# A change to a kernel

A Trainium2 kernel in raw Bass. Each change is traced through the code before it is run; then its result is given, and at the end why.

## The inputs

From the reference program:

~~~python
kernel_name = 'mk_vit_tower_d1_tok_img2048_r4_af148f'
~~~

The reference program's inputs, by name, type and shape:

~~~text
x: float32 [8, 256, 64, 2]
L0_tok_log_dt: float32 [256]
L0_tok_log_w_real: float32 [256, 64]
L0_tok_w_imag: float32 [256, 64]
L0_attn_w_q: float32 [512, 2048]
L0_attn_w_k: float32 [512, 512]
L0_attn_w_v: float32 [512, 512]
L0_attn_w_o: float32 [2048, 512]
L0_ffn_select_weight: float32 [8, 512, 8]
L0_ffn_select_mean_diff: float32 [8, 512]
L0_ffn_imp_center: float32 [8]
L0_ffn_imp_slope: float32 [8]
L0_ffn_lora_update: float32 [8, 512, 8]
L0_ffn_lora_degen: float32 [8, 512, 8]
L0_ffn_bias_w: float32 [8, 512]
L0_ffn_debias_w: float32 [8, 512]
~~~

## The kernel

This version passes the check below. Parts that the changes do not touch are left out, as marked.

~~~python
from contextlib import ExitStack
import numpy as np
import concourse.bass as bass
from concourse import mybir
F32 = mybir.dt.float32
F32R = mybir.dt.float32r
I32 = mybir.dt.int32
ALU = mybir.AluOpType
ACT = mybir.ActivationFunctionType
AX = mybir.AxisListType
P = 128
NB = 8
S = 256
D = 512
NS = 64
NH, NKV, HD = 16, 4, 128
NG = NKV
QH = NH // NKV
KC = D // P
TT = S // P
WC = HD + 2 * HD + QH * HD
# ... lines 22 to 30 left out
EPS = 1e-5
# ... lines 32 to 34 left out
C_COS, C_SIN, C_MASK, C_ID, C_L, C_RANK, C_ONES, C_QUARTER, C_POW, C_EPS = 0, 256, 512, 768, 896, 920, 928, 1056, 1057, 1059
C_ALL = 1061
# ... lines 37 to 53 left out
NCK = KC + QH
# ... lines 55 to 68 left out
def steps(engine, body, unrolled=()):
    for g in range(NG):
        for lo, hi in [(b, b + 1) for b in range(RUNS[g][0][0], NB)] if g in unrolled else RUNS[g]:
# ... lines 72 to 76 left out
def w_width(g):
    return WC if g % 2 == 0 else WC - HD
# ... lines 79 to 92 left out
def tower(nc, mix_c, mix_s, log_dt, log_wr, w_im, w_qkv, w_o, w_gate, w_gmul, w_upd, centers, slopes, consts, out):
# ... lines 94 to 96 left out
    with top:
        def sem(name):
            return top.enter_context(nc.semaphore(name))
# ... lines 100 to 102 left out
        banks = [quad[:, k, :] for k in range(4)]
        pair = top.enter_context(nc.psum_tensor("bank_pair", [P, 2, 512], F32))
        banks += [pair[:, k, :] for k in range(2)]
        banks += [top.enter_context(nc.psum_tensor(f"bank{k}", [P, 512], F32)) for k in range(6, 8)]
# ... lines 107 to 111 left out
        wk = sb("w_hi", [P, KC, WC], F32R)
        wl = sb("w_lo", [P, KC, WC], F32R)
        raw = sb("raw", [P, 2, WC])
        cst = sb("cst", [P, C_ALL])
# ... lines 116 to 118 left out
        ident = cst[:, C_ID:C_ID + P]
# ... lines 120 to 196 left out
            late_sets[k]["xn"] = sb(f"late_xn{k}", [P, TT, D], F32, late)[:]
        mt_both = sb("mt_both", [MC, 2 * S], F32, late)
        late.close()
        xt_h = sb("xt_hi", [P, NB, KC, S], F32R)
        xt_l = sb("xt_lo", [P, NB, KC, S], F32R)
        woh = sb("wo_hi", [P, QH, D], F32R)
        wol = sb("wo_lo", [P, QH, D], F32R)
# ... lines 204 to 216 left out
        xn = norm_mem[:, 0:TT * D].rearrange("p (t d) -> p t d", t=TT)
        xnt = norm_mem[:, TT * D:2 * TT * D].rearrange("p (k s) -> p k s", k=KC)
        stats = sb("stats", [P, TT, 6])
# ... lines 220 to 222 left out
        norm_sets = [carve(sb("norm_set", [P, SET])[:])] + late_sets
        norm_sets[0]["xn"] = xn
        late_fifth["mv"], late_fifth["rstd"] = norm_sets[0]["mv"], norm_sets[0]["rstd"]
        def norm_set(m):
            return norm_sets[m - (2 * NB - 4)] if isinstance(m, int) and m > 2 * NB - 4 else norm_sets[0]
# ... lines 228 to 234 left out
        def raw_chunk(n):
            width = w_width(n // NCK) if n % NCK < KC else D
            k = raw_slot(n)
            if k >= 4:
                return raw_more[:, k - 4, 0:width]
            return raw[:, k, 0:width] if k < 2 else norm_mem[:, (k - 2) * WC:(k - 2) * WC + width]
        def dve_splits(n):
            return n >= NCK and n % NCK == KC - 1
        def wait_split(engine, n):
            by_dve = sum(dve_splits(m) for m in range(n + 1))
            engine.wait_ge(w_lo, n + 1 - by_dve)
# ... lines 246 to 251 left out
        cst_in, par_in, mix_in, gate_in = sem("cst_in"), sem("par_in"), sem("mix_in"), sem("gate_in")
        raw_in = [sem(f"raw_in{k}") for k in range(6)]
        w_hi, w_lo, w_lo_dve = sem("w_hi_done"), sem("w_lo_done"), sem("w_lo_dve_done")
        chain, nrm_parts, nrm_sum = sem("dve_chain"), sem("nrm_parts"), sem("nrm_sum")
        mag_ready, ang_ready, trig_ready = sem("mag_ready"), sem("angles_ready"), sem("trig_ready")
        abs_done, v_done, u_done, rot_done = sem("abs_done"), sem("v_table"), sem("u_table"), sem("rotated_v")
        wim_in, d_poles, pa_pool, pool_prod, p_mag, p_prod, pa_done, pb_done = (
            sem("wim_in"), sem("d_of_poles"), sem("pa_of_pool"), sem("pool_products"), sem("p_times_mag"), sem("p_products"), sem("pa_ready"), sem("pb_ready"))
        left_ready, t2_done = sem("left_ready"), sem("t2_done")
        b_ready, edges, g1_ready, g2_ready, mixed, evac, xd_out = (
            sem("b_ready"), sem("b_edges"), sem("g1_ready"), sem("g2_ready"), sem("mixed_ready"), sem("evacuated"),
            [sem("xd_out0"), sem("xd_out1")])
        x_first, x_second, x_third, x_rest = sem("x_first"), sem("x_second"), sem("x_third"), sem("x_rest")
        tile_var, tile_eps, tile_rstd, tile_xn = (
            sem("last_tile_var"), sem("last_tile_eps"), sem("last_tile_rstd"), sem("last_tile_xn"))
# ... lines 267 to 272 stand in the diff
        xt_ready, xt_hi, xt_lo = sem("xt_ready"), sem("xt_hi_done"), sem("xt_lo_done")
        proj, swapped, kq_cos, rot_sin, kq_rot, kq_hi, kq_lo = (
            sem("proj_ready"), sem("swapped"), sem("kq_cos"), sem("rot_sin"), sem("kq_rotated"), sem("kq_hi_done"),
            sem("kq_lo_done"))
        s_ready, s_masked, p_exp, r_ready, p_norm = (
            sem("scores_ready"), sem("scores_masked"), sem("p_exp"), sem("rinv_ready"), sem("p_norm"))
        tr_ready, pt_hi, pt_lo = sem("tr_ready"), sem("pt_hi_done"), sem("pt_lo_done")
        v_ready, v_hi, v_lo = sem("v_ready"), sem("v_hi_done"), sem("v_lo_done")
        v_next_done, v_stored, v_loaded, ffn_in = sem("v_next_done"), sem("v_stored"), sem("v_loaded"), sem("ffn_in")
        pv_ready, ot_hi, ot_lo = sem("pv_ready"), sem("ot_hi_done"), sem("ot_lo_done")
        o_ready, x_added = sem("o_ready"), sem("x_added")
        f_ready, f_read, gate, e_ready, m_ready = (
            sem("f_ready"), sem("f_read"), sem("gate_chain"), sem("gate_exp"), sem("m_ready"))
        xn_scaled, xn_added, x7_added = sem("xn_scaled"), sem("xn_added"), sem("last_xn_added")
        mt_ready, mt_done, d_ready, out_ready, stored = (
            sem("mt_ready"), sem("mt_done"), sem("d_ready"), sem("out_ready"), sem("stored"))
        block = top.enter_context(nc.Block())
        def half_rows(hh):
            return slice(hh * NS, (hh + 1) * NS)
        def tokens_of(hh, t):
            first = hh * P + t * NS
            return slice(first, first + NS)
        def store_half(engine, bb, t, hh):
# ... lines 296 to 305 stand in the diff
            return bank[:].rearrange("p (h t c) -> p h t c", t=TT, c=P // 2)
        def v_of(half):
            return banks[0].rearrange("p (t c) -> p t c", t=TT)[:, :, half * HD:(half + 1) * HD]
        def d_turn(bb):
            return 2 * NB - 3 - bb if isinstance(bb, int) and bb >= NB - 2 else bb
        def wait_apart(engine, signal, value, slot):
            engine.wait_ge(signal, value)
            if signal in (ln_var, early_var, r_ready, gate):
                nc.gpsimd.tensor_tensor(spare[:, slot:slot + 1], cst[0:1, 0:1], cst[0:1, 0:1], ALU.add)
            else:
                nc.vector.tensor_copy(spare[:, slot:slot + 1], cst[0:1, 0:1])
        @block.sync
        def _(sp):
            sp.dma_start(lg[:, 0, :], log_dt.rearrange("(hh h) -> hh h", hh=2).unsqueeze(1).to_broadcast(
                [2, NS, P])).then_inc(par_in, 16)
            sp.dma_start(wim[:], w_im).then_inc(wim_in, 16)
            sp.dma_start(cst[:], consts).then_inc(cst_in, 16)
            def load_raw(n):
                g, k = divmod(n, NCK)
# ... lines 325 to 330 stand in the diff
                    sp.dma_start(raw_chunk(n)[:, 0:WC - HD], w_qkv[g, k]).then_inc(raw_in[raw_slot(n)], 16)
                    if g % 2 == 0:
                        sp.dma_start(raw_chunk(n)[:, WC - HD:WC], w_qkv[g + 1, k, :, HD:2 * HD]).then_inc(
                            raw_in[raw_slot(n)], 16)
                else:
                    sp.dma_start(raw_chunk(n), w_o[g, k - KC]).then_inc(raw_in[raw_slot(n)], 16)
            for n in range(KC):
                load_raw(n)
            for hh in range(2):
                rows, cols = slice(hh * NS, (hh + 1) * NS), slice(hh * P, (hh + 1) * P)
                sp.dma_start(cre[rows].rearrange("p q e -> p (q e)"),
                             mix_c[0:NS, cols, :].rearrange("p h c -> p (h c)")).then_inc(mix_in, 16)
                for r in range(2):
                    sp.dma_start(cim[rows, :, r, :],
                                 mix_s[0:NS, cols, :].rearrange("p (q h) c -> p q (h c)", q=NQ)).then_inc(mix_in, 16)
            sp.dma_start(fw_mix[:], w_gate).then_inc(gate_in, 16)
            sp.dma_start(dbs[:], w_gmul).then_inc(gate_in, 16)
            sp.dma_start(ctr[:], centers.unsqueeze(0).to_broadcast([P, NE])).then_inc(gate_in, 16)
            sp.dma_start(slp[:], slopes.unsqueeze(0).to_broadcast([P, NE])).then_inc(gate_in, 16)
            rows = x_dram.rearrange("(hh q m t) c (a j) -> q hh (t c a) m j", hh=2, q=NQ, t=2, j=64)
            def store_mixed(q, s, evacuated):
                sp.wait_ge(evac, evacuated)
                for hh in range(2):
                    sp.dma_start(rows[q, hh], st[s][:, hh, :, :]).then_inc(xd_out[s], 16)
            def load_tokens(t, b, done):
                for hh in range(2):
                    sp.dma_start(x[half_rows(hh), t, b, :], x_dram[tokens_of(hh, t), b, :]).then_inc(done, 16)
            with sp.Fori(0, NQ // 4) as it:
                for s in range(2):
                    store_mixed(it * 2 + s, s, it * 2 + (s + 1))
# ... lines 361 to 367 stand in the diff
            store_mixed(NQ - 1, 1, NQ)
            for s in range(2):
                sp.wait_ge(xd_out[s], 16 * 2 * (NQ // 2))
            load_tokens(1, 0, x_first)
            load_tokens(1, 1, x_second)
            load_tokens(1, 2, x_third)
            load_raw(KC)
            load_raw(KC + 1)
            for b in range(3, NB):
                load_tokens(1, b, x_rest)
            later = v_next[:].rearrange("p t d -> p (t d)")
            def store_v(g, b):
                sp.wait_ge(v_next_done, (g // 2) * NB + b + 1)
                sp.dma_start(v_dram[b], later).then_inc(v_stored, 16)
            def load_v(g, b):
                sp.wait_ge(v_stored, 16 * (g // 2 + 1) * NB)
                if b:
                    sp.wait_ge(v_lo, g * NB + b)
                sp.dma_start(later, v_dram[b]).then_inc(v_loaded, 16)
            def load_ffn():
                wait_split(sp, NCK * NG - QH)
                sp.dma_start(fw[:], w_gate).then_inc(ffn_in, 16)
                wait_split(sp, NCK * NG - QH + 1)
                sp.dma_start(dw[:], w_upd).then_inc(ffn_in, 16)
# ... lines 392 to 421 left out
            def store_tile(bb, t, counted, halves=range(2)):
                sp.wait_ge(out_ready, counted)
                for hh in halves:
                    store_half(sp, bb, t, hh)
            with sp.Fori(0, NB - 2) as bb:
# ... lines 427 to 430 left out
                    store_tile(bb, t, 2 * (NB - 2 + k) + t + 1, (0,))
            sp.wait_ge(stored, 16 * 2 * NB * TT)
        @block.gpsimd
        def _(pool):
# ... lines 435 to 445 stand in the diff
                    grid(g2[s][:]),
                    cim[:, q].rearrange("p r (h c) -> p (r h) c", c=NB).unsqueeze(3).to_broadcast([P, 2 * QH8, NB, LE]),
                    pb[:, q].rearrange("p r (h a) -> p (r h) a", a=LE).unsqueeze(2).to_broadcast([P, 2 * QH8, NB, LE]),
# ... lines 449 to 460 left out
            nc.gpsimd.tensor_tensor(nrm[:], nrm[:], wsq[:], ALU.add).then_inc(nrm_parts, 1)
# ... lines 462 to 479 left out
            nc.gpsimd.tensor_tensor(pa[:, second, 0, :], pq[2][:], pq[3][:], ALU.add).then_inc(pa_pool, 1)
# ... lines 481 to 484 left out
            for hh in range(2):
                if hh:
                    pool.wait_ge(pb_done, 2)
                with pool.Fori(hh * NQ // 4 or 1, (hh + 1) * NQ // 4) as it:
                    for s in range(2):
                        pool.wait_ge(mixed, it * 2 + (s - 1))
                        chunk(it * 2 + s, s)
            pool.wait_ge(pw_done, KC)
# ... lines 493 to 510 stand in the diff
                pool.wait_ge(ln_var, m + 1)
                nc.gpsimd.tensor_tensor(rstd, norm_set(m)["mv"][:, :, 1], cst[:, C_EPS:C_EPS + TT], ALU.add).then_inc(ln_pool, 1)
                pool.wait_ge(ln_pool, m + 1)
                nc.gpsimd.tensor_tensor(rstd, rstd, cst[:, C_POW:C_POW + TT], ALU.pow).then_inc(ln_rstd, 1)
            def rotate_sin(s, j):
                view, table, _, _ = rope_view(j)
                pool.wait_ge(swapped, s * 3 + (j + 1))
                nc.gpsimd.tensor_tensor(view(sw), view(sw), table(sinT), ALU.mult).then_inc(rot_sin, 1)
            def kq_rest(s, j):
                _, _, part, flat = rope_view(j)
                pool.wait_ge(kq_hi, s * 3 + (j + 1))
                nc.gpsimd.tensor_tensor(flat(kl), part(kq), flat(kh).bitcast(F32), ALU.subtract).then_inc(kq_lo, 1)
            def rotate(s):
                for j in range(3):
# ... lines 525 to 537 stand in the diff
                normed = mem["xn"]
                wait_apart(pool, gate, bb * GATE + GATE, 8)
                for t in range(TT):
                    nc.gpsimd.tensor_scalar(normed[:, t, :], normed[:, t, :], mem["one_minus"][:, t:t + 1], 1.0, ALU.mult,
                                            ALU.mult).then_inc(xn_scaled, 1)
                for t in range(TT):
                    pool.wait_ge(xn_scaled, bb * 2 + (t + 1))
                    nc.gpsimd.tensor_tensor(x[:, t, bb, :], x[:, t, bb, :], normed[:, t, :], ALU.add).then_inc(xn_added, 1)
            def normalise_probs(i):
                for j in range(QH):
                    if j % 2 == 0:
                        wait_apart(pool, r_ready, i * 2 + (j // 2 + 1), 6 + j // 2)
                    for t, cols in ((0, slice(0, P)), (1, slice(P, 3 * P))):
                        last = nc.gpsimd.tensor_scalar(sm[:, j, cols], sm[:, j, cols], rinv[:, 2 * j + t:2 * j + t + 1],
                                                       1.0, ALU.mult, ALU.mult)
                    last.then_inc(p_norm, 1)
            def step(g, b, at):
                i = b + 8 * g
                if needs_norm1(g, at):
                    norm(b + 3)
# ... lines 558 to 560 left out
                    add_normed(b - 2)
                if needs_norm2(g, at):
                    norm(b + (NB - 1))
                if g < NG - 1 and at == NB - 2:
# ... lines 565 to 570 stand in the diff
            rotate_sin(1, 0)
            for n in (KC, KC + 1):
                split_lo(n)
# ... lines 574 to 581 stand in the diff
                split_lo(k)
            steps(pool, step)
            def add_scaled(bb, t):
                pool.wait_ge(xn_scaled, bb * 2 + (t + 1))
                nc.gpsimd.tensor_tensor(x[:, t, bb, :], x[:, t, bb, :], norm_set(NB + bb)["xn"][:, t, :],
                                        ALU.add).then_inc(xn_added, 1)
            normalise_probs(NG * NB - 1)
            norm(2 * NB - 2)
            for t in range(TT):
                mem = norm_set(2 * NB - 1)
                rstd = mem["rstd"][:, t:t + 1]
                pool.wait_ge(tile_var, t + 1)
                nc.gpsimd.tensor_tensor(rstd, mem["mv"][:, t, 1:2], cst[:, C_EPS:C_EPS + 1], ALU.add).then_inc(tile_eps, 1)
                pool.wait_ge(tile_eps, t + 1)
                nc.gpsimd.tensor_tensor(rstd, rstd, cst[:, C_POW:C_POW + 1], ALU.pow).then_inc(tile_rstd, 1)
# ... lines 597 to 602 left out
        def _(act):
            def split_hi(n):
# ... lines 605 to 607 left out
                nc.scalar.activation(dst, raw_chunk(n), ACT.Copy).then_inc(w_hi, 1)
# ... lines 609 to 619 left out
            def trig(k, dst):
# ... lines 621 to 626 left out
                nc.scalar.activation(dst[:, :, 0, :], a, ACT.Sin, scale=-UNIT[k],
                                     bias=cst[:, C_QUARTER:C_QUARTER + 1]).then_inc(trig_ready, 1)
# ... lines 629 to 631 left out
            nc.scalar.activation(cos1[:], rnd[:, 0, :, 1], ACT.Sin, scale=-TWO_PI,
                                 bias=cst[:, C_QUARTER:C_QUARTER + 1]).then_inc(trig_ready, 1)
# ... lines 634 to 639 left out
            nc.scalar.activation(vrot[:, :, 1, :], vtab[:, :, 0, :], ACT.Copy).then_inc(rot_done, 1)
            def lefts(q, s):
                nc.scalar.activation(left[s].rearrange("p (r d e) -> p r d e", r=2, d=2),
                                     utab[:, q].unsqueeze(2).to_broadcast([P, 2, 2, 64]), ACT.Copy)
                nc.scalar.activation(left_c[s], cre[:, q, :], ACT.Copy).then_inc(left_ready, 1)
            def turn_p(k):
# ... lines 646 to 650 left out
                nc.scalar.activation(pb[:, qs, 1, :], pa[:, qs, 0, :], ACT.Copy, scale=-1.0).then_inc(pb_done, 1)
            def edge(q, s):
                grid = bt[s][:].rearrange("p r h (i j) -> p (r h) i j", i=LE)
                nc.scalar.activation(grid[:, :, 0, :], vtab[:, q].rearrange("p r (h j) -> p (r h) j", j=LE), ACT.Copy)
                nc.scalar.activation(grid[:, :, 1:LE, 0], utab[:, q].rearrange("p r (h i) -> p (r h) i", i=LE)[:, :, 1:LE],
                                     ACT.Copy).then_inc(edges, 1)
# ... lines 657 to 675 left out
            for lo, hi in ((1, TURN_AT), (TURN_AT, NQ // 2 - 1)):
                if lo == TURN_AT:
                    turn_p(1)
                with act.Fori(lo, hi) as it:
# ... lines 680 to 687 left out
            for s in range(2):
                act.wait_ge(mixed, NQ - 1 + s)
                act.wait_ge(xd_out[s], (NQ // 2 - 1) * 32)
                evacuate(NQ - 2 + s, s)
# ... lines 692 to 702 stand in the diff
                    nc.scalar.activation(xt_h[:, b, 2 * q:2 * q + 2, :].rearrange("p k s -> p (k s)"),
                                         banks[5 + q][:], ACT.Copy).then_inc(xt_hi, 1)
            def xt2(bb, first_bank=5):
                for q in range(2):
                    act.wait_ge(xt_ready, bb * 2 + (2 * NB + q + 1))
                    nc.scalar.activation(xnt[:, 2 * q:2 * q + 2, :].rearrange("p k s -> p (k s)"),
                                         banks[first_bank + q][:], ACT.Copy).then_inc(xt_hi, 1)
            def swap(s, parts=range(3), keys=7):
                for j in parts:
# ... lines 712 to 717 left out
                    nc.scalar.activation(view(sw)[64:128], src[0:64], ACT.Copy).then_inc(swapped, 1)
            def round_kq(s, parts=range(3)):
                for j in parts:
# ... lines 721 to 724 left out
                    nc.scalar.activation(flat(kh), part(kq), ACT.Copy).then_inc(kq_hi, 1)
            def round_v(g, b):
                if g % 2 == 0:
                    act.wait_ge(v_ready, b + ((g // 2) * NB + 1))
                    nc.scalar.activation(vh[:], v_of(0), ACT.Copy).then_inc(v_hi, 1)
                else:
                    act.wait_ge(v_loaded, b * 16 + 16 * ((g // 2) * NB + 1))
                    nc.scalar.activation(vh[:], v_next[:], ACT.Copy).then_inc(v_hi, 1)
            def keep_next_v(g, b):
                if g % 2 == 0:
# ... lines 735 to 737 left out
                    if g and isinstance(b, int) and b == 0:
                        act.wait_ge(v_lo, g * NB)
                    nc.scalar.activation(v_next[:], v_of(1), ACT.Copy).then_inc(v_next_done, 1)
            for q in range(2):
# ... lines 742 to 748 stand in the diff
            round_kq(0, (1,))
            split_hi(KC + 1)
            round_kq(0, (2,))
            round_v(0, 0)
            keep_next_v(0, 0)
            swap(1, (0,))
            def gate_exp(bb, mem=None):
                act.wait_ge(gate, bb * GATE + GATE_Z)
                z = (mem or norm_set(NB + bb))["z"]
                nc.scalar.activation(z, z, ACT.Exp, scale=-1.0).then_inc(e_ready, 1)
            def mt_evac(bb):
                act.wait_ge(mt_ready, bb + 1)
                nc.scalar.activation(mt[:], banks[7][0:MC, 0:S], ACT.Copy).then_inc(mt_done, 1)
# ... lines 762 to 769 left out
            def round_probs(i):
                for j in range(3):
                    act.wait_ge(tr_ready, i * 3 + (j + 1))
                    nc.scalar.activation(pth[:, j, :], banks[5 + j][:], ACT.Copy).then_inc(pt_hi, 1)
            def round_attn(i, first_bank=1):
                for j in range(2):
                    act.wait_ge(pv_ready, i * 2 + (j + 1))
                    nc.scalar.activation(by_rows(oth, j), natural(banks[first_bank + j]), ACT.Copy).then_inc(ot_hi, 1)
            def step(g, b, at):
# ... lines 779 to 792 left out
                if g < NG - 1 and at == NB - 2:
                    act.wait_ge(proj, (8 * (g + 1)) * 3)
                    for k in range(KC):
                        split_hi((g + 1) * NCK + k)
                if at == 0:
                    act.wait_ge(o_ready, 8 * g * 2)
                    for k in range(KC, NCK):
                        split_hi(g * NCK + k)
                keep_next_v(*after)
                round_attn(i)
                round_v(*after)
                if needs_ffn(g, at):
                    mt_evac(b - 2)
            exponents(0)
# ... lines 807 to 815 stand in the diff
            round_v(0, 1)
            for k in range(KC + 2, NCK):
                split_hi(k)
            steps(act, step)
# ... lines 820 to 822 left out
            round_probs(last)
            round_attn(last, 0)
            def scale_normed(bb):
                mem = norm_set(NB + bb)
                act.wait_ge(gate, bb * GATE + GATE_KEEP)
                for t in range(TT):
                    nc.scalar.activation(mem["xn"][:, t, :], mem["xn"][:, t, :], ACT.Copy,
# ... lines 830 to 834 left out
            for t in range(TT):
                act.wait_ge(xt_ready, 2 * (2 * NB - 1) + t + 1)
                nc.scalar.activation(xnt[:, :, t * P:(t + 1) * P], banks[3 + t][:].rearrange("p (k s) -> p k s", k=KC),
                                     ACT.Copy).then_inc(xt_hi, 1)
# ... lines 839 to 841 left out
            for k in (1, 0):
                act.wait_ge(mt_ready, NB - k)
                nc.scalar.activation(mt_both[:, k * S:(k + 1) * S], banks[1 + 6 * k][0:MC, 0:S], ACT.Copy).then_inc(mt_done, 1)
# ... lines 845 to 849 left out
        def _(dve):
# ... lines 851 to 881 left out
            def reduce_angles(k, src):
                step = ROUND / LE ** k
                link(v.tensor_scalar(flat(rnd[:, k]), flat(src), step, step, ALU.add, ALU.subtract))
                v.tensor_tensor(flat(ang[:, k]), flat(src), flat(rnd[:, k]), ALU.subtract).then_inc(ang_ready, 1)
# ... lines 886 to 955 left out
            def sum_b(s, n):
                dve.wait_ge(t2_done, n + 1)
                v.tensor_tensor(inside(s), tmp_grid, inside(s), ALU.add).then_inc(b_ready, 1)
# ... lines 959 to 988 left out
            def norm_stat(src, t):
                v.bn_stats(stats[:, t, :], src(t)).then_inc(ln_st, 1)
            def norm_collect(m):
                wait_apart(dve, ln_st, m * 2 + 2, 4)
                for t in range(TT):
                    last = v.bn_aggr(norm_set(m)["mv"][:, t, :], stats[:, t, :])
                last.then_inc(ln_var, 1)
            def norm_stats(src, m):
                for t in range(TT):
                    norm_stat(src, t)
                norm_collect(m)
            def norm_apply(src, m, second=False):
                mem = norm_set(m)
                dve.wait_ge(ln_rstd, m + 1)
                if second and isinstance(m, int) and m == NB:
                    wait_split(dve, NCK * NG - 1)
                elif second and mem is norm_sets[0]:
                    dve.wait_ge(xn_added, m * 2 - 2 * NB)
                if not isinstance(m, int) or m:
                    dve.wait_ge(xt_ready, m * 2)
                for t in range(TT):
                    last = v.tensor_scalar(mem["xn"][:, t, :], src(t), mem["mv"][:, t, 0:1], mem["rstd"][:, t:t + 1],
                                           ALU.subtract, ALU.mult)
                last.then_inc(xn_ready, 1)
            def tokens(b):
                return lambda t: x[:, t, b, :]
            def xt_rest(b):
                for q in range(2):
                    dve.wait_ge(xt_hi, b * 2 + (q + 1))
                    v.tensor_tensor(xt_l[:, b, 2 * q:2 * q + 2, :].rearrange("p k s -> p (k s)"), banks[5 + q][:],
                                    xt_h[:, b, 2 * q:2 * q + 2, :].rearrange("p k s -> p (k s)").bitcast(F32),
                                    ALU.subtract).then_inc(xt_lo, 1)
            def rope(s, j, keys=7):
                view, table, _, _ = rope_view(j)
                src = banks[keys][:, 0:S] if j == 0 else banks[j][:].rearrange("p (h s) -> p h s", h=2)
                dve.wait_ge(swapped, s * 3 + (j + 1))
                v.tensor_tensor(view(kq), src, table(cosT), ALU.mult).then_inc(kq_cos, 1)
            def rope_add(s, j):
                view, _, _, _ = rope_view(j)
                dve.wait_ge(rot_sin, s * 3 + (j + 1))
                dve.wait_ge(kq_cos, s * 3 + (j + 1))
                v.tensor_tensor(view(kq), view(kq), view(sw), ALU.add).then_inc(kq_rot, 1)
            def v_rest(g, s):
# ... lines 1032 to 1065 stand in the diff
                v.tensor_tensor(flat(kl), part(kq), flat(kh).bitcast(F32), ALU.subtract).then_inc(kq_lo, 1)
            rope(0, 0)
            dve.wait_ge(x_third, 64)
# ... lines 1069 to 1075 stand in the diff
            kq_rest(0, 1)
            rope_add(0, 2)
            kq_rest(0, 2)
            def add_output(i, b, tiles=range(TT), first_bank=3):
                for t in tiles:
                    dve.wait_ge(o_ready, i * 2 + (t + 1))
                    v.tensor_tensor(x[:, t, b, :], banks[first_bank + t][:], x[:, t, b, :], ALU.add).then_inc(x_added, 1)
            def gate_read(bb, bank=0):
                dve.wait_ge(cw_done, 1)
                dve.wait_ge(f_ready, bb + 1)
                read_gates(norm_set(NB + bb), banks[bank][:].rearrange("p (t c) -> p t c", t=TT), TT)
            def read_gates(mem, f, tiles):
                v.tensor_tensor(mem["gu"], f[:, :, 0:64], cw[:, 0:64].unsqueeze(1).to_broadcast([P, tiles, 64]), ALU.subtract)
                v.scalar_tensor_tensor(mem["score"], f[:, :, 64:72], -2.0,
                                       cw[:, 64:72].unsqueeze(1).to_broadcast([P, tiles, NE]), ALU.mult, ALU.add)
                v.tensor_tensor(mem["gm"], f[:, :, 72:FC], cw[:, 72:FC].unsqueeze(1).to_broadcast([P, tiles, 64]),
                                ALU.subtract).then_inc(f_read, 1)
# ... lines 1093 to 1106 left out
                then(v.tensor_tensor(ssq, mem["rstd"], mem["rstd"], ALU.mult))
                v.tensor_reduce(z, gu.rearrange("p t (n s) -> p t n s", n=NE), AX.X, ALU.add)
                then(v.scalar_tensor_tensor(ssq, mem["mv"][:, :, 1], float(D), ssq, ALU.mult, ALU.mult))
# ... lines 1110 to 1128 left out
            def gate_choice(bb, mem=None, tiles=TT):
                mem, n = mem or norm_set(NB + bb), [GATE_KEEP]
                then = gate_link(bb, n)
                z, rank, mm, best, first = mem["z"], mem["rank"], mem["mm"], mem["best"], mem["first"]
# ... lines 1133 to 1142 left out
            def finish(bb, in_banks=(5, 6), tiles=range(TT)):
                mem = norm_set(NB + bb)
                last_batch = isinstance(bb, int) and bb == NB - 1
                for t in tiles:
# ... lines 1147 to 1151 left out
                    v.scalar_tensor_tensor(x[:, t, bb, :], banks[in_banks[t]][:], mem["best"][:, t:t + 1],
                                           x[:, t, bb, :], ALU.mult, ALU.add).then_inc(out_ready, 1)
            def attn_rest(i, j, first_bank=1):
                dve.wait_ge(ot_hi, i * 2 + (j + 1))
                v.tensor_tensor(by_rows(otl, j), natural(banks[first_bank + j]), by_rows(oth, j).bitcast(F32),
                                ALU.subtract).then_inc(ot_lo, 1)
# ... lines 1158 to 1174 left out
            def probs_rest(i):
                for j in range(3):
                    dve.wait_ge(pt_hi, i * 3 + (j + 1))
                    v.tensor_tensor(ptl[:, j, :], banks[5 + j][:], pth[:, j, :].bitcast(F32),
                                    ALU.subtract).then_inc(pt_lo, 1)
            def step(g, b, at):
# ... lines 1181 to 1206 left out
                if g < NG - 1 and at == NB - 2:
                    n = (g + 1) * NCK + KC - 1
                    dve.wait_ge(w_hi, n + 1)
                    cols = slice(0, w_width(g + 1))
                    v.tensor_tensor(wl[:, KC - 1, cols], raw_chunk(n), wk[:, KC - 1, cols].bitcast(F32),
                                    ALU.subtract).then_inc(w_lo_dve, 1)
                add_output(i - 1, (b - 1) if at else NB - 1, (1,))
                if needs_norm2(g, at):
                    wait_apart(dve, x_added, i * 2, 5)
                    norm_stats(tokens(b - 1), b + (NB - 1))
# ... lines 1217 to 1220 left out
            norm_apply(tokens(2), 2)
            reciprocals(0, (1,))
            rope(1, 0)
            rope(1, 1)
# ... lines 1225 to 1235 stand in the diff
            last = NG * NB - 1
            masked_scores(last)
            reciprocals(last, (0,))
            norm_apply(tokens(NB - 3), 2 * NB - 3, second=True)
# ... lines 1240 to 1243 left out
            norm_stat(tokens(NB - 2), 0)
# ... lines 1245 to 1247 left out
            norm_stat(tokens(NB - 2), 1)
# ... lines 1249 to 1255 left out
            def last_stats(t):
                dve.wait_ge(x_added, 2 * last + t + 1)
                norm_stat(tokens(NB - 1), t)
                wait_apart(dve, ln_st, 2 * (2 * NB - 1) + t + 1, 4)
                v.bn_aggr(norm_set(2 * NB - 1)["mv"][:, t, :], stats[:, t, :]).then_inc(tile_var, 1)
            def last_apply(t):
                mem = norm_set(2 * NB - 1)
                dve.wait_ge(tile_rstd, t + 1)
                v.tensor_scalar(mem["xn"][:, t, :], x[:, t, NB - 1, :], mem["mv"][:, t, 0:1], mem["rstd"][:, t:t + 1],
                                ALU.subtract, ALU.mult).then_inc(tile_xn, 1)
# ... lines 1266 to 1280 left out
            for t in range(TT):
                v.scalar_tensor_tensor(x[:, t, NB - 1, :], mem["xn"][:, t, :], mem["one_minus"][:, t:t + 1],
                                       x[:, t, NB - 1, :], ALU.mult, ALU.add).then_inc(x7_added, 1)
# ... lines 1284 to 1287 left out
        def _(pe):
# ... lines 1289 to 1330 left out
                    chunk(s)
            pe.wait_ge(pw_done, KC)
            for k in range(KC):
                last = mmul(banks[7][:, 0:FC], ones[:], pw[:, k, 0:FC], start=k == 0, stop=k == KC - 1)
# ... lines 1335 to 1348 stand in the diff
                for q in range(2):
                    for k in range(2):
                        for t in range(TT):
                            col = (2 * q + k) * P
# ... lines 1353 to 1356 left out
                            last = nc.tensor.transpose(dst, normed[:, t, col:col + P], ident)
                    last.then_inc(xt_ready, 1)
            def w_parts(b, first):
                cols = slice(first, first + HD)
                return [(wk[:, k, cols], wl[:, k, cols], xt_h[:, b, k, :], xt_l[:, b, k, :]) for k in range(KC)]
# ... lines 1362 to 1367 left out
            def project_v(g, b):
                pair = lambda w, k: w[:, k, HD:].rearrange("p (n c) -> p n c", c=HD)[:, 0:6:5, :]
                for t in range(TT):
                    rows = slice(t * P, (t + 1) * P)
                    last = split_product(banks[0][:, t * 2 * HD:(t + 1) * 2 * HD].rearrange("p (n c) -> p n c", c=HD),
                                         [(xt_h[:, b, k, rows], xt_l[:, b, k, rows], pair(wk, k), pair(wl, k))
                                          for k in range(KC)])
                last.then_inc(v_ready, 1)
            def project(s, g, b, between):
# ... lines 1377 to 1380 left out
                project_q(g, b, 0)
                between()
                pe.wait_ge(ot_lo, s * 2 - 2)
                project_q(g, b, 1)
# ... lines 1385 to 1390 stand in the diff
                    last = mmul(banks[bank][:, t * S:t * S + FC], xnt[:, k, t * P:(t + 1) * P], fw[:, k, :],
                                start=k == 0, stop=k == KC - 1)
                return last
            def gate_product(bb, bank=0):
                gate_tile(0, bank)
                gate_tile(1, bank).then_inc(f_ready, 1)
            def mm_rows(bb, bank=7):
                for t in range(TT):
                    last = nc.tensor.transpose(banks[bank][0:MC, t * P:(t + 1) * P], norm_set(NB + bb)["mm"][:, t, :], ident)
# ... lines 1400 to 1403 left out
            def update_tile(rows, bank):
                mmul(banks[bank][:], rows, dw[:], start=True, stop=True).then_inc(d_ready, 1)
# ... lines 1406 to 1417 left out
            def first_tokens(b):
                pe.wait_ge(xn_ready, b + 1)
                pe.wait_ge(xt_lo, 2 * b)
                transpose_tokens(b)
            pe.wait_ge(cw_done, 1)
            pe.wait_ge(xn_ready, 1)
            half_transposes(1, (7, 3), xt_ready)
            keep_warm(1)
            wait_split(pe, KC - 2)
            pe.wait_ge(early_lo, 2)
            pe.wait_ge(xt_lo, 2)
            pe.wait_ge(cw_done, 1)
            first_keys, parts = banks[key_bank(0, 0)][:, 0:S], w_parts(0, 0)
            split_product(first_keys, parts[:KC - 1], stop=False)
# ... lines 1432 to 1438 stand in the diff
            pe.wait_ge(swapped, 1)
            pe.wait_ge(kq_cos, 1)
            project_k(0, 1)
            def scores(i, first=False, no_output=False):
                pe.wait_ge(kq_lo, i * 3 + 2)
                for j in range(QH):
                    if j == 0 and not (first or no_output):
                        pe.wait_ge(x_added, i * 2 - 2)
                    if j == 2:
                        pe.wait_ge(kq_lo, i * 3 + 3)
                        if not first:
                            pe.wait_ge(pt_lo, i * 3)
                    bank = banks[3 + j]
                    mmul(bank[:, 0:P], kq[:, 1 + j, 0:P], kq[:, 0, 0:P], start=True, stop=True, skip_group_check=True)
                    qs = slice(S + j * P, S + (j + 1) * P)
                    split_product(bank[:, P:3 * P], [(kh[:, qs], kl[:, qs], kh[:, 0:S], kl[:, 0:S])]).then_inc(s_ready, 1)
# ... lines 1455 to 1465 left out
            def attend(i, first_bank=1):
                pe.wait_ge(pt_lo, i * 3 + 3)
                pe.wait_ge(v_lo, i + 1)
                for j in range(2):
                    split_product(banks[first_bank + j][:], [(vh[:, 0, :], vl[:, 0, :], pth[:, j, :], ptl[:, j, :])], stop=False)
                    second = banks[first_bank + j][:].rearrange("p (h s) -> p h s", h=2)[:, :, P:S]
                    cols = slice(j * S, (j + 1) * S)
# ... lines 1473 to 1475 left out
            def step(g, b, at):
                i = b + 8 * g
                scores(i, no_output=g == 0 and at == 1)
                def between():
                    if needs_xt(g, at):
                        pe.wait_ge(xn_ready, b + 3)
                        pe.wait_ge(s_masked, i * 4 + 4)
                        transpose_tokens(b + 2)
                    if needs_ffn(g, at):
                        pe.wait_ge(xn_ready, b + (NB - 1))
# ... lines 1486 to 1492 left out
                def gate_part():
                    if at == 2:
                        pe.wait_ge(ffn_in, 32)
                    pe.wait_ge(xt_hi, b * 2 + (2 * NB - 2))
# ... lines 1497 to 1499 left out
                if g == 0 and at < NB - 1:
                    pe.wait_ge(xt_lo, b * 2 + 4)
                if at == NB - 1:
                    wait_split(pe, (g + 1) * NCK + KC - 1)
# ... lines 1504 to 1602 left out
def kernel(x, L0_tok_log_dt, L0_tok_log_w_real, L0_tok_w_imag, L0_attn_w_q, L0_attn_w_k, L0_attn_w_v, L0_attn_w_o,
# ... lines 1604 to 1611 left out
    wk = a(L0_attn_w_k).reshape(KC, P, NG, HD).transpose(2, 0, 1, 3)
# ... lines 1613 to 1642 left out
~~~

## The check

Each version is built for the chip and then run in the instruction-level simulator with its race detector on. The run must end, and the outputs must be finite and agree with the reference within bounds. A version can fail by a data race, a semaphore race, a deadlock, NaN or inf, wrong values, a read of memory that it has not written, or a refusal by the build. The simulator fills memory that was never written with NaN and refuses most reads of bytes that still belong to an earlier tile. The race detector takes semaphore waits and drains, with what follows from them, as order. Queue order serves between TensorE's matmuls and transposes, except in the row-tile case below; on another engine it does not order a compute instruction's write after an earlier compute instruction's read, whatever the distance. It also counts as data races, when nothing orders them, two engines on one PSUM bank and 32-partition quadrant, reads included; two matmuls from different row tiles of one tiling mode into one bank and quadrant; and two Pool instructions in which different Q7 cores both read or both write the same 16 partitions, the cores being counted from each operand's start partition. A wait on an engine's compute instruction covers its earlier compute instructions. Most reads of SBUF or PSUM bytes last written under another tensor's name are refused, padding included.

## Change 1, to the kernel above

~~~diff
--- before.py
+++ after.py
@@ -267,6 +267,7 @@
         early_var, early_pool, early_rstd, early_xn, early_xt, early_hi, early_lo, x_early = (
             sem("early_var"), sem("early_pool"), sem("early_rstd"), sem("early_xn"), sem("early_xt"), sem("early_hi"),
             sem("early_lo"), sem("x_early"))
+        x_early2, w_lo_wide = sem("x_early_second"), sem("w_lo_wide_done")
         pw_done, cw_mm, cw_done = sem("pw_done"), sem("cw_mm"), sem("cw_done")
         ln_st, ln_var, ln_pool, ln_rstd, xn_ready = (
             sem("ln_stats"), sem("ln_var"), sem("ln_pool"), sem("ln_rstd"), sem("xn_ready"))
@@ -296,10 +297,10 @@
             engine.dma_start(out[bb, tokens_of(hh, t), :], x[half_rows(hh), t, bb, :]).then_inc(stored, 16)
         def columns_of(tile, t):
             return tile.rearrange("p (hh t c) -> p t hh c", hh=2, t=TT)[:, t]
-        def columns_of_pair(tile, q, t):
-            return tile[:, 0, 2 * q:2 * q + 2, :].rearrange("p k (hh t c) -> p k t hh c", hh=2, t=TT)[:, :, t]
-        def pair_of(bank):
-            return banks[bank][:, 0:S].rearrange("p (k hh c) -> p k hh c", k=2, hh=2)
+        def columns_of_pair(tile, q, t, b=0):
+            return tile[:, b, 2 * q:2 * q + 2, :].rearrange("p k (hh t c) -> p k t hh c", hh=2, t=TT)[:, :, t]
+        def pair_of(bank, first=0):
+            return banks[bank][:, first:first + S].rearrange("p (k hh c) -> p k hh c", k=2, hh=2)
         def by_rows(tile, j):
             return tile[:].rearrange("p t h (hh c) -> p (h hh) t c", hh=2)[:, 4 * j:4 * j + 4]
         def natural(bank):
@@ -325,6 +326,8 @@
                 before = [m for m in range(n) if raw_slot(m) == raw_slot(n)]
                 if before:
                     wait_split(sp, before[-1])
+                    if before[-1] // NCK == 2 and before[-1] % NCK < KC:
+                        sp.wait_ge(w_lo_wide, KC - 1)
                 elif n >= NCK:
                     sp.wait_ge(xt_ready, 2 * NB)
                 if k < KC:
@@ -361,7 +364,7 @@
             for s in range(2):
                 sp.wait_ge(xd_out[s], 16 * 2 * (NQ // 4))
             load_tokens(0, 0, x_early)
-            for b, done in ((1, x_second), (2, x_third), (3, x_rest), (4, x_rest), (5, x_rest), (6, x_rest), (7, x_rest)):
+            for b, done in ((1, x_early2), (2, x_third), (3, x_rest), (4, x_rest), (5, x_rest), (6, x_rest), (7, x_rest)):
                 q = NQ // 2 + b - 1
                 store_mixed(q, q % 2, q + 1)
                 load_tokens(0, b, done)
@@ -435,11 +438,16 @@
             def split_lo(n):
                 k = n % NCK
                 pool.wait_ge(w_hi, n + 1)
+                cols = slice(0, w_width(n // NCK) if n < NCK else WC - HD)
                 if k < KC:
-                    hi, lo = wk[:, k, 0:w_width(n // NCK)], wl[:, k, 0:w_width(n // NCK)]
+                    hi, lo, exact = wk[:, k, cols], wl[:, k, cols], raw_chunk(n)[:, cols]
                 else:
-                    hi, lo = woh[:, k - KC, :], wol[:, k - KC, :]
-                nc.gpsimd.tensor_tensor(lo, raw_chunk(n), hi.bitcast(F32), ALU.subtract).then_inc(w_lo, 1)
+                    hi, lo, exact = woh[:, k - KC, :], wol[:, k - KC, :], raw_chunk(n)
+                nc.gpsimd.tensor_tensor(lo, exact, hi.bitcast(F32), ALU.subtract).then_inc(w_lo, 1)
+            def split_wide(n):
+                k, cols = n % NCK, slice(WC - HD, WC)
+                nc.gpsimd.tensor_tensor(wl[:, k, cols], raw_chunk(n)[:, cols], wk[:, k, cols].bitcast(F32),
+                                        ALU.subtract).then_inc(w_lo_wide, 1)
             def chunk(q, s):
                 grid = lambda t: t.rearrange("p r h (c a) -> p (r h) c a", c=NB)
                 nc.gpsimd.tensor_tensor(
@@ -493,18 +501,18 @@
             def early_norm():
                 mv, rstd = norm_set(0)["mv"], norm_set(0)["rstd"]
                 wait_apart(pool, early_var, 1, 8)
-                nc.gpsimd.tensor_scalar(rstd[:, 0:1], mv[:, 0, 1:2], EPS, 1.0, ALU.add, ALU.mult).then_inc(early_pool, 1)
+                nc.gpsimd.tensor_tensor(rstd, mv[:, :, 1], cst[:, C_EPS:C_EPS + TT], ALU.add).then_inc(early_pool, 1)
                 pool.wait_ge(early_pool, 1)
-                nc.gpsimd.tensor_tensor(rstd[:, 0:1], rstd[:, 0:1], cst[:, C_POW:C_POW + 1], ALU.pow).then_inc(early_rstd, 1)
+                nc.gpsimd.tensor_tensor(rstd, rstd, cst[:, C_POW:C_POW + TT], ALU.pow).then_inc(early_rstd, 1)
             split_lo(0)
             early_norm()
             for n in range(1, KC - 1):
                 split_lo(n)
-            def second_norm():
-                mv, rstd = norm_set(0)["mv"], norm_set(0)["rstd"]
-                pool.wait_ge(ln_var, 1)
+            def second_norm(m):
+                mv, rstd = norm_set(m)["mv"], norm_set(m)["rstd"]
+                pool.wait_ge(ln_var, m + 1)
                 nc.gpsimd.tensor_tensor(rstd[:, 1:2], mv[:, 1, 1:2], cst[:, C_EPS:C_EPS + 1], ALU.add).then_inc(ln_pool, 1)
-                pool.wait_ge(ln_pool, 1)
+                pool.wait_ge(ln_pool, m + 1)
                 nc.gpsimd.tensor_tensor(rstd[:, 1:2], rstd[:, 1:2], cst[:, C_POW:C_POW + 1], ALU.pow).then_inc(ln_rstd, 1)
             def norm(m):
                 rstd = norm_set(m)["rstd"]
@@ -525,13 +533,13 @@
                     rotate_sin(s, j)
                 for j in range(3):
                     kq_rest(s, j)
-            second_norm()
+            second_norm(0)
             pool.wait_ge(xn_ready, 1)
             split_lo(KC - 1)
-            norm(1)
+            second_norm(1)
             rotate_sin(0, 0)
+            rotate_sin(0, 1)
             norm(2)
-            rotate_sin(0, 1)
             rotate_sin(0, 2)
             def add_normed(bb):
                 mem = norm_set(NB + bb)
@@ -565,6 +573,10 @@
                     for k in range(KC):
                         if not dve_splits((g + 1) * NCK + k):
                             split_lo((g + 1) * NCK + k)
+                    if g % 2:
+                        for k in range(KC):
+                            if not dve_splits((g + 1) * NCK + k):
+                                split_wide((g + 1) * NCK + k)
                 if at == 0:
                     for k in range(KC, NCK):
                         split_lo(g * NCK + k)
@@ -574,8 +586,8 @@
             normalise_probs(0)
             rotate_sin(1, 1)
             kq_rest(1, 0)
+            rotate_sin(1, 2)
             kq_rest(1, 1)
-            rotate_sin(1, 2)
             norm(3)
             kq_rest(1, 2)
             for k in range(KC + 2, NCK):
@@ -692,11 +704,12 @@
             act.wait_ge(cw_mm, 1)
             nc.scalar.activation(cw[:], banks[7][:, 0:FC], ACT.Copy).then_inc(cw_done, 1)
             nc.scalar.activation(rinv[:, 0:1], cst[:, 0:1], ACT.Exp)
-            def xt_half(q, t, bank):
-                return nc.scalar.activation(columns_of_pair(xt_h, q, t), pair_of(bank), ACT.Copy)
-            for q in range(2):
-                act.wait_ge(early_xt, q + 1)
-                xt_half(q, 0, 5 + q).then_inc(early_hi, 1)
+            def xt_half(q, t, bank, b=0, first=0):
+                return nc.scalar.activation(columns_of_pair(xt_h, q, t, b), pair_of(bank, first), ACT.Copy)
+            for b in range(2):
+                for q in range(2):
+                    act.wait_ge(early_xt, 2 * b + q + 1)
+                    xt_half(q, 0, 5 + q, b, b * S).then_inc(early_hi, 1)
             def xt1(b):
                 for q in range(2):
                     act.wait_ge(xt_ready, b * 2 + (q + 1))
@@ -742,7 +755,9 @@
                 act.wait_ge(xt_ready, q + 1)
                 xt_half(q, 1, (7, 3)[q]).then_inc(xt_hi, 1)
             swap(0, range(2))
-            xt1(1)
+            for q in range(2):
+                act.wait_ge(xt_ready, 2 + q + 1)
+                xt_half(q, 1, 5 + q, 1).then_inc(xt_hi, 1)
             round_kq(0, (0,))
             split_hi(KC)
             swap(0, (2,))
@@ -807,9 +822,9 @@
             swap(1, (1,))
             xt1(2)
             round_kq(1, (0,))
-            round_probs(0)
             swap(1, (2,))
             round_kq(1, (1,))
+            round_probs(0)
             round_kq(1, (2,))
             keep_next_v(0, 1)
             round_attn(0)
@@ -1032,34 +1047,44 @@
                 dve.wait_ge(v_hi, s + 1)
                 v.tensor_tensor(vl[:], v_of(0) if g % 2 == 0 else v_next[:], vh[:].bitcast(F32),
                                 ALU.subtract).then_inc(v_lo, 1)
-            def half_apply(t):
-                mem = norm_set(0)
-                return v.tensor_scalar(mem["xn"][:, t, :], x[:, t, 0, :], mem["mv"][:, t, 0:1], mem["rstd"][:, t:t + 1],
+            def half_apply(t, m=0, tile=None):
+                mem, at = norm_set(m), t if tile is None else tile
+                return v.tensor_scalar(mem["xn"][:, at, :], x[:, t, m, :], mem["mv"][:, at, 0:1], mem["rstd"][:, at:at + 1],
                                        ALU.subtract, ALU.mult)
-            def half_rest(q, t, bank):
-                return v.tensor_tensor(columns_of_pair(xt_l, q, t), pair_of(bank), columns_of_pair(xt_h, q, t).bitcast(F32),
-                                       ALU.subtract)
+            def half_rest(q, t, bank, b=0, first=0):
+                return v.tensor_tensor(columns_of_pair(xt_l, q, t, b), pair_of(bank, first),
+                                       columns_of_pair(xt_h, q, t, b).bitcast(F32), ALU.subtract)
             dve.wait_ge(x_early, 32)
             norm_stat(tokens(0), 0)
-            wait_apart(dve, ln_st, 1, 4)
-            v.bn_aggr(norm_set(0)["mv"][:, 0, :], stats[:, 0, :]).then_inc(early_var, 1)
+            dve.wait_ge(x_early2, 32)
+            v.bn_stats(stats[:, 1, :], x[:, 0, 1, :]).then_inc(ln_st, 1)
+            wait_apart(dve, ln_st, 2, 4)
+            v.bn_aggr(norm_set(0)["mv"][:, 0, :], stats[:, 0, :])
+            v.bn_aggr(norm_set(0)["mv"][:, 1, :], stats[:, 1, :]).then_inc(early_var, 1)
             dve.wait_ge(early_rstd, 1)
             half_apply(0).then_inc(early_xn, 1)
-            for q in range(2):
-                dve.wait_ge(early_hi, q + 1)
-                half_rest(q, 0, 5 + q).then_inc(early_lo, 1)
+            half_apply(0, 1, 1).then_inc(early_xn, 1)
+            for b in range(2):
+                for q in range(2):
+                    dve.wait_ge(early_hi, 2 * b + q + 1)
+                    half_rest(q, 0, 5 + q, b, b * S).then_inc(early_lo, 1)
             dve.wait_ge(x_first, 32)
             norm_stat(tokens(0), 1)
-            wait_apart(dve, ln_st, 2, 4)
+            wait_apart(dve, ln_st, 3, 4)
             v.bn_aggr(norm_set(0)["mv"][:, 1, :], stats[:, 1, :]).then_inc(ln_var, 1)
             dve.wait_ge(ln_rstd, 1)
+            dve.wait_ge(early_xt, 4)
             half_apply(1).then_inc(xn_ready, 1)
             for q in range(2):
                 dve.wait_ge(xt_hi, q + 1)
                 half_rest(q, 1, (7, 3)[q]).then_inc(xt_lo, 1)
-            dve.wait_ge(x_second, 64)
-            norm_stats(tokens(1), 1)
-            norm_apply(tokens(1), 1)
+            dve.wait_ge(x_second, 32)
+            norm_stat(tokens(1), 1)
+            wait_apart(dve, ln_st, 4, 4)
+            v.bn_aggr(norm_set(1)["mv"][:, 1, :], stats[:, 1, :]).then_inc(ln_var, 1)
+            dve.wait_ge(ln_rstd, 2)
+            dve.wait_ge(xt_ready, 2)
+            half_apply(1, 1).then_inc(xn_ready, 1)
             def kq_rest(s, j):
                 _, _, part, flat = rope_view(j)
                 dve.wait_ge(kq_hi, s * 3 + (j + 1))
@@ -1069,7 +1094,9 @@
             norm_stats(tokens(2), 2)
             rope(0, 1)
             rope_add(0, 0)
-            xt_rest(1)
+            for q in range(2):
+                dve.wait_ge(xt_hi, 2 + q + 1)
+                half_rest(q, 1, 5 + q, 1).then_inc(xt_lo, 1)
             rope_add(0, 1)
             kq_rest(0, 0)
             rope(0, 2)
@@ -1225,11 +1252,11 @@
             rope_add(1, 0)
             xt_rest(2)
             rope_add(1, 1)
+            rope(1, 2)
+            rope_add(1, 2)
             probs_rest(0)
-            rope(1, 2)
             dve.wait_ge(x_rest, 16 * 4 * 5)
             norm_stats(tokens(3), 3)
-            rope_add(1, 2)
             norm_apply(tokens(3), 3)
             attn_rest(0, 0)
             steps(dve, step)
@@ -1335,14 +1362,16 @@
             last.then_inc(cw_mm, 1)
             pe.wait_ge(evac, NQ)
             keep_warm(2)
-            def half_transposes(t, in_banks, done):
+            def half_transposes(t, in_banks, done, first=0):
                 for q in range(2):
                     for k in range(2):
                         col = (2 * q + k) * P
-                        last = nc.tensor.transpose(banks[in_banks[q]][:, k * P:(k + 1) * P], xn[:, t, col:col + P], ident)
+                        last = nc.tensor.transpose(banks[in_banks[q]][:, first + k * P:first + (k + 1) * P],
+                                                   xn[:, t, col:col + P], ident)
                     last.then_inc(done, 1)
-            pe.wait_ge(early_xn, 1)
-            half_transposes(0, (5, 6), early_xt)
+            for b in range(2):
+                pe.wait_ge(early_xn, b + 1)
+                half_transposes(b, (5, 6), early_xt, b * S)
             keep_warm(4)
             def transpose_tokens(m, first_bank=5, natural=True):
                 normed = norm_set(m)["xn"]
@@ -1385,6 +1414,8 @@
                 if g % 2 == 0:
                     pe.wait_ge(v_lo, s)
                     pe.wait_ge(v_next_done, b + (g // 2) * NB)
+                    if g == 2:
+                        pe.wait_ge(w_lo_wide, KC - 1)
                     project_v(g, b)
             def gate_tile(t, bank):
                 for k in range(KC):
@@ -1432,7 +1463,9 @@
             wait_split(pe, KC - 1)
             split_product(first_keys, parts[KC - 1:], start=False).then_inc(proj, 1)
             project_q(0, 0, 0)
-            first_tokens(1)
+            pe.wait_ge(xn_ready, 2)
+            pe.wait_ge(early_lo, 4)
+            half_transposes(1, (5, 6), xt_ready)
             project_q(0, 0, 1)
             project_v(0, 0)
             pe.wait_ge(xt_lo, 4)
~~~

### Trace

1. Hunks in order.
- New semaphores `x_early2`, `w_lo_wide`.
- `columns_of_pair` takes batch `b`; `pair_of` takes column offset `first`.
- `load_raw` waits `w_lo_wide >= 3` when the slot's previous chunk is in 16..19.
- Batch 1, tile 0 load signals `x_early2`, not `x_second`.
- `split_lo` covers 640 columns for n >= 8; new `split_wide` covers 640:768.
- `early_norm` writes both `rstd` columns; `second_norm(m)`; `norm(1)` becomes `second_norm(1)`; `norm(2)` moves after `rotate_sin(0, 1)`.
- Pool step adds `split_wide` for odd g; `rotate_sin(1, 2)` moves up.
- ACT: four early copies from banks 5, 6; `xt1(1)` becomes two half copies; `round_probs(0)` moves down.
- DVE: early stats for batch 1 in slot 1 of `stats`, `mv`, `rstd`, `xn`; half forms for batch 1; `rope(1, 2)`, `rope_add(1, 2)` move before `probs_rest(0)`.
- PE: early transposes for b = 0, 1 into banks 5, 6; `w_lo_wide` wait; `first_tokens(1)` replaced.

2. Constants: KC = 4, NCK = 8, TT = 2, S = 256, WC = 128 + 256 + 512 = 896, so WC − HD = 768. Step 1 is corrected: `split_lo` covers 0:768 and `split_wide` covers 768:896. `norm_set(m)` is `norm_sets[0]` for m ≤ 12, so batches 0, 1, 2 share `xn`, `mv`, `rstd`.

3. Early PE transposes. `half_transposes(b, (5, 6), early_xt, b * S)`:
- b=0, q=0: bank 5, columns 0:256, `early_xt` = 1.
- b=0, q=1: bank 6, 0:256, `early_xt` = 2.
- `pe.wait_ge(early_xn, 2)`, then b=1, q=0: bank 5, 256:512, `early_xt` = 3.
- b=1, q=1: bank 6, 256:512, `early_xt` = 4.
All four write 128 partitions, so every quadrant. The sizes fit the 512 columns.

4. Early ACT reads. `act.wait_ge(early_xt, 2 * b + q + 1)`: at 1 it copies bank 5, 0:256; at 2 bank 6, 0:256; at 3 bank 5, 256:512; at 4 bank 6, 256:512. Each read follows the write of its own bytes.

5. Is ACT's first read of bank 5 ordered against PE's b=1 write into bank 5? The read waits on `early_xt >= 1` only, which covers the b=0, q=0 transposes and not the later ones. The b=1 write waits on `early_xn >= 2`. That increment comes from `half_apply(0, 1, 1).then_inc(early_xn, 1)`, which DVE issues directly after `half_apply(0)` and before its first `dve.wait_ge(early_hi, ...)`. Its history is `x_early`, `x_early2`, `ln_st`, `early_rstd`; none can follow ACT's copy, since that copy itself follows `early_xn >= 1`, and the only DVE wait before both applies is `early_rstd >= 1`. Between the two `half_transposes` calls PE has no other wait. So ACT reads bank 5 (0:256) and PE writes bank 5 (256:512) with no order either way. The Trainium skill, "PSUM — Partial Sum Buffer", states that different columns of one bank and quadrant still collide, and the check counts the pair as a data race. The same holds for bank 6: read at `early_xt >= 2`, write at b=1, q=1.

6. A second pair in the same place. DVE `half_rest(0, 0, 5, 0, 0)` waits `early_hi >= 1` and reads bank 5; this covers `early_xt >= 1` only, so it is also unordered with PE's b=1 write. ACT's third copy (bank 5, 256:512) waits only `early_xt >= 3`, with no wait on `early_lo`, so it and DVE's first read of bank 5 are two engines on one bank, reads included. In the old code each bank saw PE, then ACT, then DVE, in a chain of waits; the change breaks that chain.

7. Could an earlier failure come first? `x_early2` has two DMAs (hh = 0, 1), 32 in all, and the wait is 32, the full count. `x_second` keeps only `load_tokens(1, 1, x_second)`, 32, matching the new wait. `ln_st`: 1, 2 early, 3 for batch 0 tile 1, 4 for batch 1 tile 1; `norm_collect(2)` waits 2·2+2 = 6 after two more. The counts agree.

8. Early operands. `mv[:, 0, :]` and `mv[:, 1, :]` are both written before `early_var` = 1, which covers the earlier `bn_aggr`. Pool reads `mv[:, :, 1]` and `cst[:, C_EPS:C_EPS + 2]` = 1059:1061, inside C_ALL = 1061; `C_POW` 1057:1059 likewise. `pool.wait_ge(early_pool, 1)` orders the two Pool operations. `half_apply(0, 1, 1)` reads `x[:, 0, 1, :]` after `x_early2`, with `mv[:, 1, 0:1]` and `rstd[:, 1:2]` after `early_rstd`. All operands are SBUF and written, so nothing is refused here.

9. Reuse of slot 1. `half_apply(1)` rewrites `xn[:, 1]` after `dve.wait_ge(early_xt, 4)`, which closes PE's reads. `mv[:, 1, :]` is rewritten after waits on `early_hi`, which follow `early_xn >= 2`. Pool's rewrite of `rstd[:, 1:2]` follows `ln_var >= 1`, covering the earlier DVE read. `half_apply(1, 1)` waits `xt_ready >= 2`, closing the reads of batch 0 tile 1.

10. `half_transposes(1, (5, 6), xt_ready)` writes banks 5, 6 at 0:256 after `early_lo >= 4`, which follows `early_hi >= 4`; both readers are done. `xt_ready` reaches 3, 4; ACT waits 3, 4; `xt_hi` 3, 4; `xt_lo` 3, 4 meets `pe.wait_ge(xt_lo, 4)`.

11. `split_wide`. The guard is `g < NG - 1` and odd g, so g = 1 only: n = 16..19, with 19 left to DVE at full width 896. Three increments meet the waits of KC − 1 = 3 on SP and PE. Its inputs follow `w_hi` through the waits in `split_lo`. `project_v` takes blocks 0 and 5 after offset 128, columns 128:256 and 768:896, guarded at g == 2. For g = 1, 3 the width is 768 already. The lines of `raw_slot` are left out, so which chunk reuses those slots is not traced.

12. Reordered step 1 work. PE's lines that raise `proj` for s = 1 and `tr_ready` for i = 0 are partly left out, so the moves of `round_probs(0)` and `rope(1, 2)` cannot be fully traced; they come well after step 5 in any case.

13. Weighing. Counts, bounds and first writes close in steps 7 to 11. The conflict of step 5 rests on printed lines only and is missing an order on every schedule; it is met at the early transposes, before the reordered attention code. The ACT and DVE pair of step 6 follows directly. The forecast is a data race, a PSUM conflict on bank 5.

Verdict before the run: it fails with a data race (chance of passing: 4 in 100).

### Result

The version failed with a data race.

~~~text
PsumBankConflict: PSUM bank conflict (core 0): Activation READ(bank_pair) and the earlier PE WRITE(bank_pair) both use PSUM bank 5, partitions 0-31, and nothing orders them: the earlier instruction is PE instruction #1055 and engine Activation is only synchronized with PE instructions through #1051.
Prior Instruction I-5009 :  PE Matmult out=[dt.float32@bank_pair_set+896:[[1024, 128], [1, 128]]] in=[dt.float32@cst_set+768:[[1061, 128], [1, 128]], dt.float32@norm_mem_set+640:[[2048, 128], [1, 128]]] start_tensor_calc=True stop_tensor_calc=True is_transpose=True tile_size=(128, 128) tile_position=(0, 0)  update:S[early_xt]++1
Current Instruction I-1520 : ACT Activation wait:S[early_xt]>=1 out=[dt.float32r@xt_hi_set:[[8192, 128], [128, 4], [1, 64]]] in=[dt.float32@bank_pair_set+512:[[1024, 128], [1, 256]], 0, 1, 0] func=ActivationFunctionType.Copy  update:S[early_hi]++1
~~~

## Trying a fix

Step 5 found this: I-5009, at +896, is the b=1, q=0 transpose into bank 5; I-1520 waits only `early_xt >= 1`, reaching PE #1051, not #1055. PE must wait for `early_lo >= 2` before b=1, which also orders step 6's ACT–DVE pair and bank 6.

~~~diff
--- before.py
+++ after.py
@@ -1372,4 +1372,6 @@
             for b in range(2):
                 pe.wait_ge(early_xn, b + 1)
+                if b:
+                    pe.wait_ge(early_lo, 2)
                 half_transposes(b, (5, 6), early_xt, b * S)
             keep_warm(4)
~~~

`early_lo` 2 follows both b=0 copies and both DVE reads, so each bank again passes PE, ACT, DVE in a chain. No cycle arises: DVE raises it before waiting for `early_hi` 3. The counts stay. What remains is hidden: the reordered `round_probs(0)` against left-out PE lines, and whether the earlier write of `xn[:, 1]` overlaps a raw chunk in `norm_mem`, as `raw_slot` is not printed. A pass is likely. Chance of passing: 80 in 100.

The patched version passed the check.

The run confirms that the wait closes the reported conflict and that nothing else fails the check; the patched version was not run on a chip. It cures the fault: within one bank, the overlap that it removes was the fault itself. Beyond that, it holds batch 1's transposes into bank 5 until batch 0's copy and subtraction of bank 6 are done. "PE must wait for `early_lo >= 2`" is too strong: bank 5 needs `early_lo >= 1`, bank 6 needs 2. The worry over `raw_slot` was a guess at left-out lines.

## Why change 1 failed

Two engines on one PSUM bank and quadrant need order even on disjoint columns; this is the check's rule and the Trainium skill's, "PSUM — Partial Sum Buffer". Before the change each bank took one early batch, chained by `early_xt` and `early_hi`. By that page, a run on a chip goes wrong when the accesses overlap in time: status 1004 and mostly wrong reads (not run).

The trace in hindsight. The trace's forecast was right, and step 5 decided it.

Step 1 gave "640 columns" and "640:768"; the true ranges are 0:768 and 768:896, as step 2 corrected. Step 5 said "the only DVE wait before both applies is `early_rstd >= 1`"; DVE also waits `x_early >= 32`, `x_early2 >= 32` and `ln_st >= 2`, and none orders the pair.

Steps 11 (`raw_slot`) and 12 (`proj`, `tr_ready`) were left open on left-out lines. The patched version keeps that code and passes, which settles those doubts for the simulator only. Step 6's pairs were not reported; in the patched version the new wait orders them.

To carry over. When a change packs a second result into the free columns of a PSUM bank, check that any two accesses of that bank and quadrant by different engines, reads and writes alike, are ordered one way or the other. A wait on the producer of the reader's own columns is not enough.
